# Rescheduling of four of the five engine streams in the pipelined cross-attention and group-norm kernel, with the output stage split into halves

A Trainium2 kernel in raw Bass, reviewed for correctness before it was run.

## The reference

~~~python
import numpy as np
import jax
import jax.numpy as jnp
def _softmax(x, axis=-1):
    return jax.nn.softmax(x, axis=axis)
def _gelu(x):
    return jax.nn.gelu(x, approximate=True)
def _silu(x):
    return jax.nn.silu(x)
def _sigmoid(x):
    return jax.nn.sigmoid(x)
def _layernorm(x, axis=-1, eps=1e-05):
    m = jnp.mean(x, axis=axis, keepdims=True)
    v = jnp.var(x, axis=axis, keepdims=True)
    return (x - m) / jnp.sqrt(v + eps)
def _scatter_add(tgt, idx, src, axis=0):
    return tgt.at[idx].add(src)
def _segment_sum(src, seg, n):
    return jax.ops.segment_sum(src, seg, n)
kernel_name = 'mk_xattn_seq_d1_seqx_r4_5ea32c'
def setup_inputs(seed: int=0):
    np.random.seed(seed)
    _w = jnp.asarray
    def _rec_inputs():
        import jax
        import jax.numpy as jnp
        _rk = jax.random.key(seed)
        x = -0.000125 + 0.9999 * jax.random.normal(jax.random.fold_in(_rk, 1), (32, 128, 1024), jnp.float32)
        _lenS = 128 - jax.random.randint(jax.random.fold_in(_rk, 7), (32,), 0, max(1, 128 // 4) + 1, jnp.int32)
        _lenS2 = 128 - jax.random.randint(jax.random.fold_in(_rk, 8), (32,), 0, max(1, 128 // 4) + 1, jnp.int32)
        _ctx_4096P = jax.random.normal(jax.random.fold_in(_rk, 11), (32, 16, 1024), jnp.float32)
        _ctx_4096c = jax.random.dirichlet(jax.random.fold_in(_rk, 511), 0.3 * jnp.ones((16,), jnp.float32), (32, 128))
        _ctx_4096t = jnp.einsum('bsk,bkd->bsd', _ctx_4096c, _ctx_4096P)
        _ctx_4096t = _ctx_4096t * jax.lax.rsqrt(jnp.mean(jnp.square(_ctx_4096t)) + 1e-12) * 0.953939
        ctx_4096 = -1.52775e-05 + 0.999936 * (_ctx_4096t + 0.3 * jax.random.normal(jax.random.fold_in(_rk, 611), (32, 128, 1024), jnp.float32))
        return (x, ctx_4096)
    x, ctx_4096 = _rec_inputs()
    def _L0_xattn_setup():
        import jax, jax.numpy as jnp
        import numpy as np
        NUM_HEADS = 8
        EPS = 1e-05
        def _conv1x1(W, b, t):
            return jnp.einsum('oc,bcl->bol', W, t) + b[None, :, None]
        key = jax.random.key(seed)
        ks = jax.random.split(key, 12)
        B, C, E, L = (16, 128, 128, 1024)
        s = lambda k, shape, sc=1.0: jax.random.normal(k, shape, dtype=jnp.float32) * sc
        return {'x': s(ks[0], (B, E, L)), 'y': s(ks[1], (B, C, L)), 'Wq': s(ks[2], (E, C), 0.02), 'bq': jnp.zeros((E,), jnp.float32), 'Wk': s(ks[3], (E, C), 0.02), 'bk': jnp.zeros((E,), jnp.float32), 'Wv': s(ks[4], (E, E), 0.02), 'bv': jnp.zeros((E,), jnp.float32), 'Wo': s(ks[5], (E, E), 0.02), 'bo': jnp.zeros((E,), jnp.float32), 'gn_w': jnp.ones((E,), jnp.float32), 'gn_b': jnp.zeros((E,), jnp.float32)}
    _L0_xattn_all = _L0_xattn_setup()
    _L0_xattn_in = {k: v for k, v in _L0_xattn_all.items() if k in ('Wq', 'bq', 'Wk', 'bk', 'Wv', 'bv', 'Wo', 'bo', 'gn_w', 'gn_b')}
    del _L0_xattn_all
    return {'x': x, 'ctx_4096': ctx_4096, 'L0_xattn_Wq': _L0_xattn_in['Wq'], 'L0_xattn_bq': _L0_xattn_in['bq'], 'L0_xattn_Wk': _L0_xattn_in['Wk'], 'L0_xattn_bk': _L0_xattn_in['bk'], 'L0_xattn_Wv': _L0_xattn_in['Wv'], 'L0_xattn_bv': _L0_xattn_in['bv'], 'L0_xattn_Wo': _L0_xattn_in['Wo'], 'L0_xattn_bo': _L0_xattn_in['bo'], 'L0_xattn_gn_w': _L0_xattn_in['gn_w'], 'L0_xattn_gn_b': _L0_xattn_in['gn_b']}
def reference(x, ctx_4096, L0_xattn_Wq, L0_xattn_bq, L0_xattn_Wk, L0_xattn_bk, L0_xattn_Wv, L0_xattn_bv, L0_xattn_Wo, L0_xattn_bo, L0_xattn_gn_w, L0_xattn_gn_b):
    import jax
    import jax.numpy as jnp
    def _L0_xattn_ref(x, y, Wq, bq, Wk, bk, Wv, bv, Wo, bo, gn_w, gn_b):
        import jax, jax.numpy as jnp
        import numpy as np
        NUM_HEADS = 8
        EPS = 1e-05
        def _conv1x1(W, b, t):
            return jnp.einsum('oc,bcl->bol', W, t) + b[None, :, None]
        B, E, Lx = x.shape
        H = NUM_HEADS
        Dh = E // H
        q = _conv1x1(Wq, bq, y).reshape(B, H, Dh, -1)
        k = _conv1x1(Wk, bk, y).reshape(B, H, Dh, -1)
        v = _conv1x1(Wv, bv, x).reshape(B, H, Dh, Lx)
        scores = jnp.einsum('bhdl,bhel->bhde', q, k) / jnp.sqrt(jnp.float32(E))
        attn = jax.nn.softmax(scores, axis=-1)
        out = jnp.einsum('bhde,bhel->bhdl', attn, v).reshape(B, E, Lx)
        o = _conv1x1(Wo, bo, out) + x
        mu = jnp.mean(o, axis=(1, 2), keepdims=True)
        var = jnp.var(o, axis=(1, 2), keepdims=True)
        o_hat = (o - mu) * jax.lax.rsqrt(var + EPS)
        return o_hat * gn_w[None, :, None] + gn_b[None, :, None]
    x = _L0_xattn_ref(x, ctx_4096, L0_xattn_Wq, L0_xattn_bq, L0_xattn_Wk, L0_xattn_bk, L0_xattn_Wv, L0_xattn_bv, L0_xattn_Wo, L0_xattn_bo, L0_xattn_gn_w, L0_xattn_gn_b)
    return x
_drawn_inputs = setup_inputs
def setup_inputs(seed=0):
    import zlib
    import numpy as np
    out = dict(_drawn_inputs(seed))
    spreads = {'L0_xattn_bq': (0.0, 0.575),
     'L0_xattn_bk': (0.0, 0.575),
     'L0_xattn_bv': (0.0, 0.678),
     'L0_xattn_bo': (0.0, 0.1),
     'L0_xattn_gn_w': (1.0, 0.2),
     'L0_xattn_gn_b': (0.0, 0.1)}
    factors = {'ctx_4096': 4.089, 'L0_xattn_Wq': 2.903, 'L0_xattn_Wk': 2.724}
    for name, (base, spread) in spreads.items():
        noise = np.random.default_rng([zlib.crc32(name.encode()), seed]).standard_normal(out[name].shape)
        drawn = base * np.exp(spread * noise) if base else spread * noise
        out[name] = jnp.asarray(drawn.astype(out[name].dtype))
    for name, factor in factors.items():
        out[name] = (out[name] * factor).astype(out[name].dtype)
    return out
~~~

## The kernel before

This version passed the check below.

~~~python
from contextlib import ExitStack
import concourse.bass as bass
from concourse import mybir
ALU = mybir.AluOpType
ACT = mybir.ActivationFunctionType
F32 = mybir.dt.float32
F32R = mybir.dt.float32r
HEADS = 8
EPS = 1e-5
OFF_HEAD = 1e30
SLOTS = 4
LAGS = 5
EARLY = 2
WARM_UP = 8
FILL = 1
def xattn_groupnorm_kernel(nc, x, yT, weights, biases, columns, out):
    B, E, L = x.shape
    C = yT.shape[2]
    P = 128
    assert E == P and C == P and L % (4 * P) == 0 and B % SLOTS == 0
    DH = E // HEADS
    CH = L // P
    HALF = L // 2
    HCH = CH // 2
    HL = 2 * C + 2
    SCALE = float(E) ** -0.5
    with ExitStack() as ctx:
        def sb(name, shape, dt=F32):
            return ctx.enter_context(nc.sbuf_tensor(name, shape, dt))
        def ps(name, shape, dt=F32):
            return ctx.enter_context(nc.psum_tensor(name, shape, dt))
        def sem(name):
            return ctx.enter_context(nc.semaphore(name))
        y_sb = sb("y_sb", [P, SLOTS, CH, C])
        x_sb = sb("x_sb", [P, SLOTS, L])
        out_sb = sb("out_sb", [P, SLOTS, L])
        hl_sb = sb("hl_sb", [P, SLOTS, CH, HL], F32R)
        lsuma = sb("lsuma", [P, CH // 4, C])
        lsumb = sb("lsumb", [P, CH // 4, C])
        lsum2 = sb("lsum2", [P, CH // 4, C])
        lsum = sb("lsum", [P, 2, C], F32R)
        b2_sb = sb("b2_sb", [P, 2, C], F32R)
        g_sb = sb("g_sb", [P, 2, C])
        s_sb = sb("s_sb", [P, 2])
        p_sb = sb("p_sb", [P, 2, E])
        sbk_sb = sb("sbk_sb", [P, 2, E])
        sc_sb = sb("sc_sb", [P, 2, E])
        a_sb = sb("a_sb", [P, 2, E])
        r_sb = sb("r_sb", [P, 2, E])
        m_sb = sb("m_sb", [P, 2, E + 1])
        smin = sb("smin", [P, 2])
        zsum = sb("zsum", [P, 2])
        zinv = sb("zinv", [P, 2])
        bn = sb("bn", [P, 2, 2, 6])
        mv = sb("mv", [P, 2, 2])
        colsum = sb("colsum", [P, 2])
        st_in = sb("st_in", [P, 2, 3])
        cp = sb("cp", [P, 2])
        nvar = sb("nvar", [P, 2])
        veps = sb("veps", [P, 2])
        rstd = sb("rstd", [P, 2])
        wshift = sb("wshift", [P, 2])
        gain = sb("gain", [P, 3])
        shift = sb("shift", [P, 3])
        w_in = sb("w_in", [P, 4, P])
        wkT, woT, wv = w_in[:, 1, :], w_in[:, 2, :], w_in[:, 3, :]
        wqT = sb("wqT", [P, P])
        ident = sb("ident", [P, P + 1])
        ident_r = sb("ident_r", [P, P], F32R)
        onesn = sb("onesn", [P, P])
        ones_r = sb("ones_r", [P, 2], F32R)
        mask = sb("mask", [P, HEADS, DH])
        diag = sb("diag", [P, 2, E])
        bqB = sb("bqB", [P, E])
        bkB = sb("bkB", [P, E])
        bq_col = sb("bq_col", [P, 1])
        k0 = sb("k0", [P, E])
        cols = sb("cols", [P, 6])
        bq_raw, bk_raw, bv, bo, gn_w, gn_b = cols[:, 0:1], cols[:, 1:2], cols[:, 2:3], cols[:, 3:4], cols[:, 4:5], cols[:, 5:6]
        nhalf = sb("nhalf", [P, 1])
        warm = sb("warm", [P, 1])
        g_ps = ps("g_ps", [P, 512])
        ps_ps = ps("ps_ps", [P, 4, P])
        rm_ps = ps("rm_ps", [P, 512])
        st_ps = ps("st_ps", [P, 512])
        o_ps = ps("o_ps", [P, 2, L])
        row_ps = rm_ps[:, 0:2 * E].rearrange("p (v e) -> p v e", v=2)
        p_ps, sc_ps, r_ps, m_ps = ps_ps[:, 0, :], ps_ps[:, 1, :], rm_ps[:, 0:P], rm_ps[:, 256:256 + E + 1]
        s_ps = g_ps[:, 2 * C:2 * C + 1]
        early_ps = st_ps[:, 4:4 + 2 * EARLY]
        o_last = [g_ps[:, :], ps_ps[:, :, :].rearrange("p a b -> p (a b)")]
        y_in = [sem(f"y_in{k}") for k in range(SLOTS)]
        x_in = [sem(f"x_in{k}") for k in range(SLOTS)]
        out_done = [sem(f"out_done{k}") for k in range(SLOTS)]
        w_loaded = sem("w_loaded")
        c_loaded = sem("c_loaded")
        const_pool = sem("const_pool")
        const_dve = sem("const_dve")
        rows_ready = sem("rows_ready")
        bq_copied = sem("bq_copied")
        bk_copied = sem("bk_copied")
        wq_scaled = sem("wq_scaled")
        k0_ready = sem("k0_ready")
        h_ready = sem("h_ready")
        l_ready = sem("l_ready")
        lsuma_ready = sem("lsuma_ready")
        lsumb_ready = sem("lsumb_ready")
        lsum2_ready = sem("lsum2_ready")
        lsum_ready = sem("lsum_ready")
        hl_ready = sem("hl_ready")
        b2_copied = sem("b2_copied")
        g_ready = sem("g_ready")
        g_copied = sem("g_copied")
        s_copied = sem("s_copied")
        p_ready = sem("p_ready")
        p_copied = sem("p_copied")
        sbk_ready = sem("sbk_ready")
        sc_ready = sem("sc_ready")
        smin_ready = sem("smin_ready")
        exp_done = sem("exp_done")
        zinv_ready = sem("zinv_ready")
        a_ready = sem("a_ready")
        r_ready = sem("r_ready")
        r_copied = sem("r_copied")
        m_ready = sem("m_ready")
        m_copied = sem("m_copied")
        o_ready = sem("o_ready")
        bn_done = sem("bn_done")
        mv_ready = sem("mv_ready")
        pivot_ready = sem("pivot_ready")
        dev_ready = sem("dev_ready")
        q_ready = sem("q_ready")
        st_ready = sem("st_ready")
        nvar_ready = sem("nvar_ready")
        veps_ready = sem("veps_ready")
        rstd_ready = sem("rstd_ready")
        wshift_ready = sem("wshift_ready")
        affine_ready = sem("affine_ready")
        affine_dve = sem("affine_dve")
        normed = sem("normed")
        normed_dve = sem("normed_dve")
        LAST = B - 1
        def live(b):
            return 0 <= b < B
        def loads(b):
            return 16 * (b // SLOTS + 1)
        def batch(dram, b):
            return dram[bass.ds(b, 1)].rearrange("a p l -> p (a l)")
        def half_of(half):
            return slice(half * HALF, (half + 1) * HALF)
        def o_half(b, half):
            return o_last[half] if b == LAST else o_ps[:, b % 2, half_of(half)]
        block = ctx.enter_context(nc.Block())
        @block.sync
        def _(sp):
            def load_y(b):
                if not live(b):
                    return
                if b >= SLOTS:
                    sp.wait_ge(l_ready, 2 * (b - SLOTS + 1))
                sp.dma_start(y_sb[:, b % SLOTS, :, :].rearrange("p j c -> p (j c)"),
                             yT[bass.ds(b, 1)].rearrange("a (p j) c -> p (a j c)", p=P)).then_inc(y_in[b % SLOTS], 16)
            def load_x(b):
                if not live(b):
                    return
                if b >= SLOTS:
                    sp.wait_ge(o_ready, 2 * (b - SLOTS + 1))
                sp.dma_start(x_sb[:, b % SLOTS, :], batch(x, b)).then_inc(x_in[b % SLOTS], 16)
            def store(b):
                if not live(b):
                    return
                if b == LAST:
                    sp.wait_ge(normed_dve, 1)
                    sp.dma_start(batch(out, b)[:, half_of(1)], out_sb[:, b % SLOTS, half_of(1)]).then_inc(out_done[b % SLOTS], 16)
                    return
                sp.wait_ge(normed, b + 1)
                sp.dma_start(batch(out, b), out_sb[:, b % SLOTS, :]).then_inc(out_done[b % SLOTS], 16)
            for b in range(SLOTS):
                load_y(b)
            for t in range(B + LAGS):
                if t >= 1:
                    load_y(t + SLOTS - 1)
                load_x(t)
                store(t - 5)
            for k in range(SLOTS):
                sp.wait_ge(out_done[k], 16 * (B // SLOTS + (k == LAST % SLOTS)))
        @block.gpsimd
        def _(pool):
            nc.gpsimd.memset(nhalf[:, :], -0.5).then_inc(const_pool, 1)
            nc.gpsimd.memset(ident[:, 0:P], 0.0).then_inc(const_pool, 1)
            nc.gpsimd.memset(mask[:, :, :], 0.0).then_inc(const_pool, 1)
            pool.wait_ge(const_pool, 3)
            nc.gpsimd.affine_select(out=ident[:, 0:P], in_=ident[:, 0:P], compare_op=ALU.not_equal, fill=1.0,
                                    base=0, pattern=[[-1, P]], channel_multiplier=1).then_inc(const_pool, 1)
            nc.gpsimd.affine_select(out=mask[:, :, :], in_=mask[:, :, :], compare_op=ALU.is_ge, fill=OFF_HEAD,
                                    base=0, pattern=[[-DH, HEADS], [0, DH]], channel_multiplier=1).then_inc(const_pool, 1)
            pool.wait_ge(const_pool, 5)
            nc.gpsimd.affine_select(out=mask[:, :, :], in_=mask[:, :, :], compare_op=ALU.is_ge, fill=OFF_HEAD,
                                    base=DH - 1, pattern=[[DH, HEADS], [0, DH]], channel_multiplier=-1).then_inc(const_pool, 1)
            def low(b, half):
                return hl_sb[:, b % SLOTS, half * HCH:(half + 1) * HCH, C:2 * C].bitcast(F32)
            def fold_first(b):
                if not EARLY <= b < B:
                    return
                n = b - EARLY
                pool.wait_ge(l_ready, 2 * b + 1)
                if n >= 1:
                    pool.wait_ge(lsum2_ready, n)
                part = low(b, 0)
                nc.gpsimd.tensor_tensor(lsuma[:, :, :], part[:, 0:HCH // 2, :], part[:, HCH // 2:HCH, :],
                                        ALU.add).then_inc(lsuma_ready, 1)
            def fold_second(b):
                if not EARLY <= b < B:
                    return
                n = b - EARLY
                pool.wait_ge(l_ready, 2 * b + 2)
                if n >= 1:
                    pool.wait_ge(lsum2_ready, n)
                part = low(b, 1)
                nc.gpsimd.tensor_tensor(lsumb[:, :, :], part[:, 0:HCH // 2, :], part[:, HCH // 2:HCH, :],
                                        ALU.add).then_inc(lsumb_ready, 1)
            def fold_sum(b):
                if not EARLY <= b < B:
                    return
                n = b - EARLY
                pool.wait_ge(lsuma_ready, n + 1)
                pool.wait_ge(lsumb_ready, n + 1)
                if n >= 1:
                    pool.wait_ge(lsum_ready, n)
                nc.gpsimd.tensor_tensor(lsum2[:, :, :], lsuma[:, :, :], lsumb[:, :, :], ALU.add).then_inc(lsum2_ready, 1)
            def fold_last(b):
                if not EARLY <= b < B:
                    return
                n = b - EARLY
                pool.wait_ge(lsum2_ready, n + 1)
                if n >= 2:
                    pool.wait_ge(g_ready, b - 1)
                nc.gpsimd.tensor_tensor(lsum[:, b % 2, :], lsum2[:, 0, :], lsum2[:, 1, :], ALU.add).then_inc(lsum_ready, 1)
            def inverse_deviation(b):
                if not live(b):
                    return
                pool.wait_ge(veps_ready, b + 1)
                if b >= 2:
                    pool.wait_ge(affine_ready, b - 1)
                nc.gpsimd.tensor_tensor(rstd[:, b % 2:b % 2 + 1], veps[:, b % 2:b % 2 + 1], nhalf[:, :], ALU.pow).then_inc(rstd_ready, 1)
            for t in range(B + LAGS):
                inverse_deviation(t - 5)
                fold_second(t - 1)
                fold_sum(t - 1)
                fold_last(t - 1)
                fold_first(t)
        @block.scalar
        def _(act):
            act.wait_ge(const_pool, 1)
            nc.scalar.activation(warm[:, :], nhalf[:, :], ACT.Exp)
            act.dma_start(cols[:, :], columns).then_inc(c_loaded, 16)
            act.dma_start(w_in[:, :, :].rearrange("p w c -> p (w c)"), weights).then_inc(w_loaded, 16)
            def round_half(b, half):
                if not live(b):
                    return
                if half == 0:
                    act.wait_ge(y_in[b % SLOTS], loads(b))
                    if b >= SLOTS:
                        act.wait_ge(g_ready, b - SLOTS + 1)
                chunks = slice(half * HCH, (half + 1) * HCH)
                nc.scalar.copy(hl_sb[:, b % SLOTS, chunks, 0:C], y_sb[:, b % SLOTS, chunks, :]).then_inc(h_ready, 1)
            def bias_rows():
                act.wait_ge(rows_ready, 1)
                nc.scalar.copy(bqB[:, :], row_ps[:, 0, :]).then_inc(bq_copied, 1)
                nc.scalar.copy(bkB[:, :], row_ps[:, 1, :]).then_inc(bk_copied, 1)
            def copy_cross(b):
                if not live(b):
                    return
                act.wait_ge(hl_ready, b + 1)
                if b >= 2:
                    act.wait_ge(g_copied, b - 1)
                nc.scalar.copy(b2_sb[:, b % 2, :], g_ps[:, C:2 * C]).then_inc(b2_copied, 1)
            def scale_bk(b):
                if not live(b):
                    return
                if b == 0:
                    act.wait_ge(bk_copied, 1)
                act.wait_ge(s_copied, b + 1)
                if b >= 2:
                    act.wait_ge(sc_ready, b - 1)
                nc.scalar.mul(sbk_sb[:, b % 2, :], bkB[:, :], s_sb[:, b % 2:b % 2 + 1]).then_inc(sbk_ready, 1)
            def exponential(b):
                if not live(b):
                    return
                act.wait_ge(smin_ready, b + 1)
                if b >= 2:
                    act.wait_ge(r_ready, b - 1)
                nc.scalar.activation(a_sb[:, b % 2, :], sc_sb[:, b % 2, :], ACT.Exp, bias=smin[:, b % 2:b % 2 + 1], scale=-1.0,
                                     accum_out=zsum[:, b % 2:b % 2 + 1]).then_inc(exp_done, 1)
            def normalise(b):
                if not live(b):
                    return
                act.wait_ge(zinv_ready, b + 1)
                nc.scalar.mul(a_sb[:, b % 2, :], a_sb[:, b % 2, :], zinv[:, b % 2:b % 2 + 1]).then_inc(a_ready, 1)
            def copy_r(b):
                if not live(b):
                    return
                act.wait_ge(r_ready, b + 1)
                if b >= 2:
                    act.wait_ge(m_ready, b - 1)
                nc.scalar.copy(r_sb[:, b % 2, :], r_ps).then_inc(r_copied, 1)
            def gain_and_shift(b):
                if not 0 <= b < LAST:
                    return
                if b == 0:
                    act.wait_ge(c_loaded, 16)
                act.wait_ge(rstd_ready, b + 1)
                nc.scalar.mul(gain[:, b % 2:b % 2 + 1], gn_w, rstd[:, b % 2:b % 2 + 1])
                act.wait_ge(wshift_ready, b + 1)
                nc.scalar.activation(shift[:, b % 2:b % 2 + 1], wshift[:, b % 2:b % 2 + 1], ACT.Identity,
                                     bias=gn_b, scale=rstd[:, b % 2:b % 2 + 1]).then_inc(affine_ready, 1)
            def output(b):
                if not live(b):
                    return
                if b >= SLOTS:
                    act.wait_ge(out_done[b % SLOTS], loads(b - SLOTS))
                if b == LAST:
                    act.wait_ge(affine_dve, 1)
                    nc.scalar.activation(out_sb[:, b % SLOTS, half_of(0)], o_half(b, 0), ACT.Identity,
                                         bias=shift[:, 2:3], scale=gain[:, 2:3]).then_inc(normed, 1)
                    act.wait_ge(normed, B)
                    act.dma_start(batch(out, b)[:, half_of(0)], out_sb[:, b % SLOTS, half_of(0)]).then_inc(out_done[b % SLOTS], 16)
                    return
                act.wait_ge(affine_ready, b + 1)
                nc.scalar.activation(out_sb[:, b % SLOTS, :], o_ps[:, b % 2, :], ACT.Identity,
                                     bias=shift[:, b % 2:b % 2 + 1], scale=gain[:, b % 2:b % 2 + 1]).then_inc(normed, 1)
            for t in range(B + LAGS):
                exponential(t - 3)
                normalise(t - 3)
                gain_and_shift(t - 5)
                scale_bk(t - 2)
                copy_r(t - 3)
                round_half(t, 0)
                output(t - 5)
                if t == 0:
                    round_half(0, 1)
                    bias_rows()
                if t == 1:
                    round_half(1, 1)
                copy_cross(t - 1)
                if t > 1:
                    round_half(t, 1)
        @block.vector
        def _(dve):
            nc.vector.memset(onesn[:, :], -1.0 / E).then_inc(const_dve, 1)
            nc.vector.memset(ones_r[:, :].bitcast(F32), 1.0).then_inc(const_dve, 1)
            nc.vector.memset(hl_sb[:, :, :, 2 * C:HL].bitcast(F32), 1.0).then_inc(const_dve, 1)
            dve.wait_ge(const_pool, 6)
            nc.vector.tensor_copy(ident_r[:, :], ident[:, 0:P]).then_inc(const_dve, 1)
            dve.wait_ge(c_loaded, 16)
            nc.vector.tensor_scalar(diag[:, 0, :], ident[:, 0:P], bq_raw, SCALE * E, ALU.mult, ALU.mult).then_inc(const_dve, 1)
            nc.vector.tensor_scalar(diag[:, 1, :], ident[:, 0:P], bk_raw, -float(E), ALU.mult, ALU.mult).then_inc(const_dve, 1)
            nc.vector.tensor_scalar(bq_col[:, :], bq_raw, -SCALE * L, None, ALU.mult).then_inc(const_dve, 1)
            def rest_half(b, half):
                if not live(b):
                    return
                chunks = slice(half * HCH, (half + 1) * HCH)
                dve.wait_ge(h_ready, 2 * b + 1 + half)
                nc.vector.tensor_tensor(hl_sb[:, b % SLOTS, chunks, C:2 * C], y_sb[:, b % SLOTS, chunks, :],
                                        hl_sb[:, b % SLOTS, chunks, 0:C].bitcast(F32), ALU.subtract).then_inc(l_ready, 1)
            def scale_wq():
                dve.wait_ge(w_loaded, 16)
                nc.vector.tensor_scalar(wqT[:, :], w_in[:, 0, :], -SCALE, None, ALU.mult).then_inc(wq_scaled, 1)
            def mask_and_bias():
                dve.wait_ge(bk_copied, 1)
                dve.wait_ge(const_dve, 7)
                nc.vector.scalar_tensor_tensor(out=k0[:, :], in0=bkB[:, :], scalar=bq_col[:, :],
                                               in1=mask[:, :, :].rearrange("p h d -> p (h d)"),
                                               op0=ALU.mult, op1=ALU.add).then_inc(k0_ready, 1)
            def add_gram(b):
                if not live(b):
                    return
                dve.wait_ge(g_ready, b + 1)
                if b >= 2:
                    dve.wait_ge(p_ready, b - 1)
                nc.vector.tensor_tensor(g_sb[:, b % 2, :], g_ps[:, 0:C], b2_sb[:, b % 2, :].bitcast(F32), ALU.add).then_inc(g_copied, 1)
            def copy_sum(b):
                if not live(b):
                    return
                dve.wait_ge(g_ready, b + 1)
                if b >= 2:
                    dve.wait_ge(sbk_ready, b - 1)
                if b < EARLY:
                    nc.vector.tensor_scalar(s_sb[:, b % 2:b % 2 + 1], s_ps, early_ps[:, 2 * b:2 * b + 1], None, ALU.add).then_inc(s_copied, 1)
                else:
                    nc.vector.tensor_copy(s_sb[:, b % 2:b % 2 + 1], s_ps).then_inc(s_copied, 1)
            def add_query_bias(b):
                if not live(b):
                    return
                if b == 0:
                    dve.wait_ge(bq_copied, 1)
                dve.wait_ge(s_copied, b + 1)
                dve.wait_ge(p_ready, b + 1)
                if b >= 2:
                    dve.wait_ge(sc_ready, b - 1)
                nc.vector.scalar_tensor_tensor(out=p_sb[:, b % 2, :], in0=bqB[:, :], scalar=s_sb[:, b % 2:b % 2 + 1],
                                               in1=p_ps, op0=ALU.mult, op1=ALU.add).then_inc(p_copied, 1)
            def minimum(b):
                if not live(b):
                    return
                if b == 0:
                    dve.wait_ge(k0_ready, 1)
                if b >= 2:
                    dve.wait_ge(exp_done, b - 1)
                dve.wait_ge(sc_ready, b + 1)
                nc.vector.tensor_tensor_reduce(out=sc_sb[:, b % 2, :], in0=sc_ps, in1=k0[:, :], scale=1.0,
                                               scalar=3e38, op0=ALU.add, op1=ALU.min,
                                               accum_out=smin[:, b % 2:b % 2 + 1]).then_inc(smin_ready, 1)
            def invert_sum(b):
                if not live(b):
                    return
                dve.wait_ge(exp_done, b + 1)
                nc.vector.reciprocal(zinv[:, b % 2:b % 2 + 1], zsum[:, b % 2:b % 2 + 1]).then_inc(zinv_ready, 1)
            def fold_matrix(b):
                if not live(b):
                    return
                dve.wait_ge(m_ready, b + 1)
                nc.vector.tensor_tensor_reduce(out=m_sb[:, b % 2, 0:E], in0=m_ps[:, 0:E], in1=ident[:, 0:P], scale=1.0,
                                               scalar=0.0, op0=ALU.add, op1=ALU.add, accum_out=colsum[:, b % 2:b % 2 + 1])
                nc.vector.tensor_tensor(m_sb[:, b % 2, E:E + 1], m_ps[:, E:E + 1], bo, ALU.add).then_inc(m_copied, 1)
            def pivot_column(b):
                if not live(b):
                    return
                dve.wait_ge(x_in[b % SLOTS], loads(b))
                dve.wait_ge(m_copied, b + 1)
                nc.vector.scalar_tensor_tensor(out=st_in[:, (b + 1) % 2, 2:3], in0=colsum[:, b % 2:b % 2 + 1],
                                               scalar=x_sb[:, b % SLOTS, 0:1], in1=m_sb[:, b % 2, E:E + 1],
                                               op0=ALU.mult, op1=ALU.add).then_inc(pivot_ready, 1)
            def statistics_of(b, half):
                if not live(b):
                    return
                dve.wait_ge(o_ready, 2 * b + 1 + half)
                nc.vector.bn_stats(bn[:, b % 2, half, :], o_half(b, half)).then_inc(bn_done, 1)
            def aggregate(b):
                if not live(b):
                    return
                dve.wait_ge(bn_done, 2 * b + 2)
                nc.vector.bn_aggr(mv[:, b % 2, :], bn[:, b % 2, :, :].rearrange("p a b -> p (a b)")).then_inc(mv_ready, 1)
            def deviation(b):
                if not live(b):
                    return
                dve.wait_ge(mv_ready, b + 1)
                nc.vector.tensor_tensor(st_in[:, b % 2, 0:1], mv[:, b % 2, 0:1], cp[:, b % 2:b % 2 + 1], ALU.add).then_inc(dev_ready, 1)
            def square(b):
                if not live(b):
                    return
                dve.wait_ge(dev_ready, b + 1)
                nc.vector.tensor_scalar(st_in[:, b % 2, 1:2], st_in[:, b % 2, 0:1], st_in[:, b % 2, 0:1], mv[:, b % 2, 1:2],
                                        ALU.mult, ALU.add).then_inc(q_ready, 1)
            def negative_variance(b):
                if not live(b):
                    return
                dve.wait_ge(st_ready, b + 2)
                nc.vector.tensor_scalar(nvar[:, b % 2:b % 2 + 1], st_ps[:, 0:1], st_ps[:, 0:1], st_ps[:, 1:2],
                                        ALU.mult, ALU.add).then_inc(nvar_ready, 1)
            def shift_by_pivot(b):
                if not live(b):
                    return
                dve.wait_ge(st_ready, b + 1)
                nc.vector.tensor_tensor(cp[:, b % 2:b % 2 + 1], m_sb[:, b % 2, E:E + 1], st_ps[:, 2:3], ALU.add)
            def weighted_shift(b):
                if not live(b):
                    return
                if b >= 2:
                    dve.wait_ge(affine_ready, b - 1)
                dve.wait_ge(st_ready, b + 2)
                nc.vector.scalar_tensor_tensor(out=wshift[:, b % 2:b % 2 + 1], in0=st_ps[:, 0:1], scalar=cp[:, b % 2:b % 2 + 1],
                                               in1=gn_w, op0=ALU.add, op1=ALU.mult).then_inc(wshift_ready, 1)
            def variance(b):
                if not live(b):
                    return
                dve.wait_ge(nvar_ready, b + 1)
                nc.vector.tensor_scalar(veps[:, b % 2:b % 2 + 1], nvar[:, b % 2:b % 2 + 1], -1.0, EPS,
                                        ALU.mult, ALU.add).then_inc(veps_ready, 1)
            def last_output():
                h = LAST % 2
                dve.wait_ge(rstd_ready, B)
                nc.vector.tensor_tensor(gain[:, 2:3], gn_w, rstd[:, h:h + 1], ALU.mult)
                dve.wait_ge(wshift_ready, B)
                nc.vector.scalar_tensor_tensor(out=shift[:, 2:3], in0=wshift[:, h:h + 1], scalar=rstd[:, h:h + 1],
                                               in1=gn_b, op0=ALU.mult, op1=ALU.add).then_inc(affine_dve, 1)
                dve.wait_ge(out_done[LAST % SLOTS], loads(LAST - SLOTS))
                dve.wait_ge(affine_dve, 1)
                nc.vector.tensor_scalar(out_sb[:, LAST % SLOTS, half_of(1)], o_half(LAST, 1), gain[:, 2:3],
                                        shift[:, 2:3], ALU.mult, ALU.add).then_inc(normed_dve, 1)
            for t in range(B + LAGS):
                copy_sum(t - 2)
                rest_half(t - 1, 1)
                statistics_of(t - 4, 0)
                statistics_of(t - 4, 1)
                add_query_bias(t - 2)
                aggregate(t - 4)
                deviation(t - 4)
                fold_matrix(t - 3)
                square(t - 4)
                pivot_column(t - 3)
                rest_half(t, 0)
                if t == 1:
                    scale_wq()
                if t == 2:
                    mask_and_bias()
                minimum(t - 2)
                negative_variance(t - 4)
                shift_by_pivot(t - 3)
                weighted_shift(t - 4)
                variance(t - 4)
                add_gram(t - 1)
                invert_sum(t - 2)
            last_output()
        @block.tensor
        def _(pe):
            def product(dst, lhsT, rhs, start=True, stop=True, **more):
                return nc.tensor.matmul(dst, lhsT, rhs, start=start, stop=stop, **more)
            def keep_busy(count):
                for _ in range(count):
                    product(o_ps[:, 1, 0:P], onesn[:, :], onesn[:, :])
            def gram(b, half):
                if not live(b):
                    return
                pe.wait_ge(l_ready, 2 * b + 1 + half)
                if half == 0 and b >= 1:
                    pe.wait_ge(g_copied, b)
                    pe.wait_ge(s_copied, b)
                for c in range(half * HCH, (half + 1) * HCH):
                    mm = product(g_ps[:, 0:HL], hl_sb[:, b % SLOTS, c, 0:C], hl_sb[:, b % SLOTS, c, :],
                                 start=(c == 0), stop=(c == CH - 1))
                if half == 1:
                    mm.then_inc(hl_ready, 1)
            def transpose_cross(b):
                if not live(b):
                    return
                pe.wait_ge(b2_copied, b + 1)
                transposed = product(g_ps[:, 0:C], b2_sb[:, b % 2, :], ident_r[:, :], start=False, skip_group_check=True)
                if b < EARLY:
                    for c in range(CH):
                        low = product(early_ps[:, 2 * b:2 * b + 2], hl_sb[:, b, c, C:2 * C], ones_r[:, :],
                                      start=(c == 0), stop=(c == CH - 1))
                    low.then_inc(g_ready, 1)
                else:
                    pe.wait_ge(lsum_ready, b - EARLY + 1)
                    product(g_ps[:, 2 * C:HL], lsum[:, b % 2, :], ones_r[:, :], start=False,
                            skip_group_check=True).then_inc(g_ready, 1)
            def query(b):
                if not live(b):
                    return
                if b == 0:
                    pe.wait_ge(wq_scaled, 1)
                pe.wait_ge(g_copied, b + 1)
                if b >= 1:
                    pe.wait_ge(smin_ready, b)
                product(p_ps, g_sb[:, b % 2, :], wqT[:, :]).then_inc(p_ready, 1)
            def scores(b):
                if not live(b):
                    return
                pe.wait_ge(p_copied, b + 1)
                pe.wait_ge(sbk_ready, b + 1)
                product(sc_ps, p_sb[:, b % 2, :], wkT, stop=False)
                product(sc_ps, wqT[:, :], sbk_sb[:, b % 2, :], start=False).then_inc(sc_ready, 1)
            def softmax_product(b):
                if not live(b):
                    return
                pe.wait_ge(a_ready, b + 1)
                if b >= 1:
                    pe.wait_ge(m_copied, b)
                product(r_ps, a_sb[:, b % 2, :], woT).then_inc(r_ready, 1)
            def value_product(b):
                if not live(b):
                    return
                pe.wait_ge(r_copied, b + 1)
                product(m_ps[:, 0:E], wv, r_sb[:, b % 2, :])
                product(m_ps[:, E:E + 1], r_sb[:, b % 2, :], bv).then_inc(m_ready, 1)
            def input_product(b, half):
                if not live(b):
                    return
                if half == 0:
                    pe.wait_ge(m_copied, b + 1)
                    pe.wait_ge(x_in[b % SLOTS], loads(b))
                    if 2 <= b < LAST:
                        pe.wait_ge(normed, b - 1)
                product(o_half(b, half), m_sb[:, b % 2, 0:E], x_sb[:, b % SLOTS, half_of(half)]).then_inc(o_ready, 1)
            def statistics(b):
                if live(b):
                    pe.wait_ge(q_ready, b + 1)
                if live(b + 1):
                    pe.wait_ge(pivot_ready, b + 2)
                if live(b) or live(b + 1):
                    part = slice(0 if live(b) else 2, 3 if live(b + 1) else 2)
                    product(st_ps[:, part], onesn[:, :], st_in[:, b % 2, part]).then_inc(st_ready, 1)
            pe.wait_ge(const_dve, 1)
            keep_busy(WARM_UP)
            pe.wait_ge(const_dve, 6)
            product(row_ps[:, :, :].rearrange("p v e -> p (v e)"), onesn[:, :],
                    diag[:, :, :].rearrange("p v e -> p (v e)")).then_inc(rows_ready, 1)
            for t in range(B + LAGS):
                input_product(t - 4, 0)
                input_product(t - 4, 1)
                softmax_product(t - 3)
                query(t - 2)
                gram(t - 1, 0)
                value_product(t - 3)
                gram(t - 1, 1)
                scores(t - 2)
                statistics(t - 4)
                transpose_cross(t - 1)
                if t == 1 or t == 2:
                    keep_busy(FILL)
_INS = ['x', 'ctx', 'weights', 'biases', 'columns']
_OUTS = [((32, 128, 1024), 'float32')]
def kernel(x, ctx_4096, L0_xattn_Wq, L0_xattn_bq, L0_xattn_Wk, L0_xattn_bk, L0_xattn_Wv, L0_xattn_bv,
           L0_xattn_Wo, L0_xattn_bo, L0_xattn_gn_w, L0_xattn_gn_b):
    import numpy as _np
    import concourse.bacc as _bacc
    from concourse import mybir as _mybir
    from concourse.bass_utils import run_bass_kernel_spmd as _run
    Wq, Wk, Wv, Wo = (_np.asarray(w) for w in (L0_xattn_Wq, L0_xattn_Wk, L0_xattn_Wv, L0_xattn_Wo))
    laid_out = {
        "x": _np.asarray(x),
        "ctx": _np.swapaxes(_np.asarray(ctx_4096), 1, 2),
        "weights": _np.concatenate([Wq.T, Wk.T, Wo.T, Wv], axis=1),
        "biases": _np.stack([_np.asarray(v) for v in (L0_xattn_bq, L0_xattn_bk)]),
        "columns": _np.stack([_np.asarray(v) for v in (L0_xattn_bq, L0_xattn_bk, L0_xattn_bv, L0_xattn_bo,
                                                       L0_xattn_gn_w, L0_xattn_gn_b)], axis=1),
    }
    nc = _bacc.Bacc("TRN2", target_bir_lowering=False, num_devices=1)
    arrays, args = {}, []
    for name in _INS:
        a = _np.ascontiguousarray(laid_out[name])
        arrays[f"in_{name}_dram"] = a
        args.append(nc.dram_tensor(f"in_{name}_dram", a.shape, _mybir.dt.from_np(a.dtype), kind="ExternalInput").ap())
    for i, (shape, dtype) in enumerate(_OUTS):
        dt = _mybir.dt.from_np(_np.dtype(dtype))
        args.append(nc.dram_tensor(f"out_{i}_dram", shape, dt, kind="ExternalOutput").ap())
    xattn_groupnorm_kernel(nc, *args)
    r = _run(nc, [arrays], core_ids=[0])
    got = tuple(r.results[0][f"out_{i}_dram"] for i in range(len(_OUTS)))
    return got[0]
~~~

## The change

The change reorders the trips of the pool, scalar, vector and tensor engines so that the work of neighbouring batches overlaps better. Rounding runs one trip ahead, the exponential moves to the end of the trip that produces its scores, `fold_second` and `fold_sum` on the pool move into the trip of their own batch, and the statistics tail moves one trip later. The final affine is split into two halves that count `normed` twice per batch. The tensor engine can then refill one half of `o_ps` while the scalar engine still reads the other half.

~~~diff
--- before.py
+++ after.py
@@ -172,9 +172,9 @@
                 if b == LAST:
                     sp.wait_ge(normed_dve, 1)
                     sp.dma_start(batch(out, b)[:, half_of(1)], out_sb[:, b % SLOTS, half_of(1)]).then_inc(out_done[b % SLOTS], 16)
                     return
-                sp.wait_ge(normed, b + 1)
+                sp.wait_ge(normed, 2 * b + 2)
                 sp.dma_start(batch(out, b), out_sb[:, b % SLOTS, :]).then_inc(out_done[b % SLOTS], 16)
             for b in range(SLOTS):
                 load_y(b)
             for t in range(B + LAGS):
@@ -244,12 +244,12 @@
                     pool.wait_ge(affine_ready, b - 1)
                 nc.gpsimd.tensor_tensor(rstd[:, b % 2:b % 2 + 1], veps[:, b % 2:b % 2 + 1], nhalf[:, :], ALU.pow).then_inc(rstd_ready, 1)
             for t in range(B + LAGS):
                 inverse_deviation(t - 5)
-                fold_second(t - 1)
-                fold_sum(t - 1)
+                fold_first(t)
                 fold_last(t - 1)
-                fold_first(t)
+                fold_second(t)
+                fold_sum(t)
         @block.scalar
         def _(act):
             act.wait_ge(const_pool, 1)
             nc.scalar.activation(warm[:, :], nhalf[:, :], ACT.Exp)
@@ -313,39 +313,36 @@
                 nc.scalar.mul(gain[:, b % 2:b % 2 + 1], gn_w, rstd[:, b % 2:b % 2 + 1])
                 act.wait_ge(wshift_ready, b + 1)
                 nc.scalar.activation(shift[:, b % 2:b % 2 + 1], wshift[:, b % 2:b % 2 + 1], ACT.Identity,
                                      bias=gn_b, scale=rstd[:, b % 2:b % 2 + 1]).then_inc(affine_ready, 1)
-            def output(b):
-                if not live(b):
-                    return
-                if b >= SLOTS:
+            def output(b, half):
+                if not live(b) or b == LAST and half == 1:
+                    return
+                if b >= SLOTS and half == 0:
                     act.wait_ge(out_done[b % SLOTS], loads(b - SLOTS))
                 if b == LAST:
                     act.wait_ge(affine_dve, 1)
-                    nc.scalar.activation(out_sb[:, b % SLOTS, half_of(0)], o_half(b, 0), ACT.Identity,
-                                         bias=shift[:, 2:3], scale=gain[:, 2:3]).then_inc(normed, 1)
-                    act.wait_ge(normed, B)
+                else:
+                    act.wait_ge(affine_ready, b + 1)
+                k = 2 if b == LAST else b % 2
+                nc.scalar.activation(out_sb[:, b % SLOTS, half_of(half)], o_half(b, half), ACT.Identity,
+                                     bias=shift[:, k:k + 1], scale=gain[:, k:k + 1]).then_inc(normed, 1)
+                if b == LAST:
+                    act.wait_ge(normed, 2 * LAST + 1)
                     act.dma_start(batch(out, b)[:, half_of(0)], out_sb[:, b % SLOTS, half_of(0)]).then_inc(out_done[b % SLOTS], 16)
-                    return
-                act.wait_ge(affine_ready, b + 1)
-                nc.scalar.activation(out_sb[:, b % SLOTS, :], o_ps[:, b % 2, :], ACT.Identity,
-                                     bias=shift[:, b % 2:b % 2 + 1], scale=gain[:, b % 2:b % 2 + 1]).then_inc(normed, 1)
-            for t in range(B + LAGS):
-                exponential(t - 3)
+            for t in range(-1, B + LAGS):
                 normalise(t - 3)
-                gain_and_shift(t - 5)
+                round_half(t + 1, 0)
                 scale_bk(t - 2)
                 copy_r(t - 3)
-                round_half(t, 0)
-                output(t - 5)
-                if t == 0:
-                    round_half(0, 1)
+                gain_and_shift(t - 5)
+                output(t - 5, 0)
+                copy_cross(t - 1)
+                output(t - 5, 1)
+                exponential(t - 2)
+                round_half(t + 1, 1)
+                if t == -1:
                     bias_rows()
-                if t == 1:
-                    round_half(1, 1)
-                copy_cross(t - 1)
-                if t > 1:
-                    round_half(t, 1)
         @block.vector
         def _(dve):
             nc.vector.memset(onesn[:, :], -1.0 / E).then_inc(const_dve, 1)
             nc.vector.memset(ones_r[:, :].bitcast(F32), 1.0).then_inc(const_dve, 1)
@@ -487,31 +484,31 @@
                 dve.wait_ge(out_done[LAST % SLOTS], loads(LAST - SLOTS))
                 dve.wait_ge(affine_dve, 1)
                 nc.vector.tensor_scalar(out_sb[:, LAST % SLOTS, half_of(1)], o_half(LAST, 1), gain[:, 2:3],
                                         shift[:, 2:3], ALU.mult, ALU.add).then_inc(normed_dve, 1)
-            for t in range(B + LAGS):
+            for t in range(B + LAGS + 1):
                 copy_sum(t - 2)
-                rest_half(t - 1, 1)
-                statistics_of(t - 4, 0)
-                statistics_of(t - 4, 1)
-                add_query_bias(t - 2)
-                aggregate(t - 4)
-                deviation(t - 4)
-                fold_matrix(t - 3)
-                square(t - 4)
-                pivot_column(t - 3)
-                rest_half(t, 0)
-                if t == 1:
-                    scale_wq()
+                invert_sum(t - 3)
                 if t == 2:
                     mask_and_bias()
+                rest_half(t, 0)
+                negative_variance(t - 5)
+                shift_by_pivot(t - 4)
+                variance(t - 5)
+                weighted_shift(t - 5)
+                rest_half(t, 1)
+                if t == 0:
+                    scale_wq()
+                statistics_of(t - 4, 0)
+                add_query_bias(t - 2)
+                statistics_of(t - 4, 1)
+                fold_matrix(t - 3)
+                aggregate(t - 4)
                 minimum(t - 2)
-                negative_variance(t - 4)
-                shift_by_pivot(t - 3)
-                weighted_shift(t - 4)
-                variance(t - 4)
+                deviation(t - 4)
                 add_gram(t - 1)
-                invert_sum(t - 2)
+                pivot_column(t - 3)
+                square(t - 4)
             last_output()
         @block.tensor
         def _(pe):
             def product(dst, lhsT, rhs, start=True, stop=True, **more):
@@ -579,10 +576,10 @@
                     return
                 if half == 0:
                     pe.wait_ge(m_copied, b + 1)
                     pe.wait_ge(x_in[b % SLOTS], loads(b))
-                    if 2 <= b < LAST:
-                        pe.wait_ge(normed, b - 1)
+                if 2 <= b < LAST:
+                    pe.wait_ge(normed, 2 * (b - 2) + 1 + half)
                 product(o_half(b, half), m_sb[:, b % 2, 0:E], x_sb[:, b % SLOTS, half_of(half)]).then_inc(o_ready, 1)
             def statistics(b):
                 if live(b):
                     pe.wait_ge(q_ready, b + 1)
@@ -595,18 +592,18 @@
             keep_busy(WARM_UP)
             pe.wait_ge(const_dve, 6)
             product(row_ps[:, :, :].rearrange("p v e -> p (v e)"), onesn[:, :],
                     diag[:, :, :].rearrange("p v e -> p (v e)")).then_inc(rows_ready, 1)
-            for t in range(B + LAGS):
+            for t in range(B + LAGS + 1):
                 input_product(t - 4, 0)
+                query(t - 2)
+                statistics(t - 5)
                 input_product(t - 4, 1)
                 softmax_product(t - 3)
-                query(t - 2)
                 gram(t - 1, 0)
+                gram(t - 1, 1)
                 value_product(t - 3)
-                gram(t - 1, 1)
                 scores(t - 2)
-                statistics(t - 4)
                 transpose_cross(t - 1)
                 if t == 1 or t == 2:
                     keep_busy(FILL)
 _INS = ['x', 'ctx', 'weights', 'biases', 'columns']
~~~

## The check

The check is the build for the chip, then a run in the instruction-level simulator with its race detector on. The run must end, and the outputs must be finite and agree with the reference within bounds. The ways it can end:

A. it passes
B. a data race: two accesses to the same memory (SBUF, PSUM or DRAM) that nothing orders, a PSUM bank conflict among them
C. a semaphore race: a wait that different increments can meet, or an increment or clear that is not ordered with a wait and can change what the wait sees
D. deadlock or hang: instructions wait on each other for ever, whether the build finds the cycle, the simulator stops, or the run times out
E. NaN or inf turns up in an output or on the way
F. wrong values: finite, but they differ from the reference by more than the check allows
G. a read of memory that was never written or still holds another tile's data, or an access out of bounds
H. the build refuses the kernel: no space, an operand or instruction that the hardware rules do not allow, or a check of the builder such as low-precision accumulation
I. the chip stops the program with an error

## The review, before the run

**Counts.** `output(b, half)` raises `normed` to 2b+1 and then 2b+2.
- The store waits for `2 * b + 2`.
- `input_product` waits for `2 * (b - 2) + 1 + half`, which is exactly the output of the same half two batches earlier.
- For LAST = 31 one half is counted: 62 + 1 = 63 = `2 * LAST + 1`.
- `out_done[3]` gets seven full stores plus two halves, and the final wait is 16·9.
- `st_ready` reaches 33, with `statistics(31)` at trip 36, inside `range(B + LAGS + 1)`.

**Deadlock.** At trip t, PE needs `m_copied`, `g_copied`, `smin_ready`, `q_ready` and `pivot_ready` from DVE trip t-1. It also needs `normed` from ACT trip t-1.
- Within a trip, `copy_sum` and `invert_sum` come first on DVE, and `normalise` comes first on ACT.
- Pool's `fold_last(t-1)` needs `rest_half(t, 0)` and `variance(t-5)`. Both precede anything on DVE that needs `transpose_cross(t-1)`.
- ACT at trip -1 needs only loads and the row product, and the row product needs only constants and the load behind `c_loaded`. No cycle was found.

**PSUM.** Each half of `o_ps` is one 2 KiB bank, so writing half 0 beside a read of half 1 is allowed under the bank × quadrant rule in the Trainium skill's "PSUM — Partial Sum Buffer".
- `st_ps`: `statistics(b+1)` waits for `square(b+1)`, which follows all reads of batch b's statistics on DVE.
- `rm_ps`, `ps_ps` and `g_ps` keep their waits on `m_copied`, `r_copied`, `smin_ready`, `g_copied` and `s_copied`. The LAST reuse of `g_ps` and `ps_ps` follows `m_copied` 32.

**SBUF reuse found safe.**
- `x_sb`: `load_x(b)` waits for `input_product(b-4, 1)`. `statistics(b-5)` now sits just before that product and waits for `pivot_column(b-4)`.
- `hl_sb`: `g_ready` covers PE, and through `lsum_ready` it covers the pool reads.
- `lsuma`, `lsumb`, `lsum2`, `lsum`: each has its own wait, and `fold_last(t - 1)` precedes `fold_sum(t)`.
- `a_sb`, `zsum`, `zinv`, `sc_sb`, `st_in`, `wshift`, `rstd`: ordered by explicit waits or by earlier DVE waits.

**Least trusted: `veps`.** It has two columns. DVE `variance(b)` writes column b%2, and Pool `inverse_deviation(b)` reads it in `ALU.pow`. `variance` waits only for `nvar_ready`, so nothing in it protects the pool's read of batch b-2.

The old order ran `weighted_shift(b)` first. Its `dve.wait_ge(affine_ready, b - 1)` implies `gain_and_shift(b-2)`, hence `rstd_ready`, hence the finished pool read. The new order is `variance(t - 5)` and then `weighted_shift(t - 5)`, so that cover comes too late. The preceding `weighted_shift(b-1)` proves only batch b-3.

For b = 2..30 another path remains. `statistics_of(b, 0)` waits for `input_product(b, 0)`, which waits for `normed` of batch b-2, which follows `rstd_ready` for b-2.

For b = 31 that path is missing, because the `normed` wait is under `if 2 <= b < LAST`. The latest facts DVE holds before `variance(31)` are these:
- `affine_ready` ≥ 29 from `weighted_shift(30)`, which is `gain_and_shift(28)`.
- `m_ready` 32, through `copy_r(31)`, which ACT issues before `gain_and_shift(29)`.
- `normed` ≥ 58 through PE, which is batch 28.
- `lsum_ready` ≥ 30, which is `fold_last(31)` in pool trip 32, after `inverse_deviation(27)`.

None implies `inverse_deviation(29)`, which reads `veps[:, 1:2]`. `variance(31)` writes the same column. The two are about two trips apart in time, so the values should come out right. Formally, though, the write and the read are unordered. A detector that follows the exact increment each wait needs will report this. One that credits a wait with later increments already seen could miss it.

**Numerics and build.** The arithmetic, shapes, dtypes and allocations are unchanged. The split activation uses the same gain and shift columns.

Chances: A 0.22, B 0.70, C 0.02, D 0.03, E 0.00, F 0.01, G 0.01, H 0.01, I 0.00.

Forecast: B

## The result

The version failed with a data race.

~~~text
RaceCondition: Single-core race (core 0)
WRITE(veps) without proper synchronization with prior op READ(veps) which is Pool instruction #161, but this WRITE is only synchronized with Pool instructions through #160.
Prior Instruction I-728 :  PL TensorTensor wait:S[affine_ready]>=28 out=[dt.float32@rstd_set+1:[[2, 128], [1, 1]]] in=[dt.float32@veps_set+1:[[2, 128], [1, 1]], dt.float32@nhalf_set:[[1, 128], [1, 1]]] op=AluOpType.pow  update:S[rstd_ready]++1
Current Instruction I-3002 : DVE TensorScalarPtr wait:S[nvar_ready]>=32 out=[dt.float32@veps_set+1:[[2, 128], [1, 1]]] in=[dt.float32@nvar_set+1:[[2, 128], [1, 1]], -1, 0.00001] op0=AluOpType.mult reverse0=False op1=AluOpType.add reverse1=False apply_transpose=False is_tensor_scalar_addr=False is_scalar_tensor_tensor=False is_tensor_tensor_scan=False negate_second_output=False  update:S[veps_ready]++1
~~~

## The repair

A later version passed the same check. Against the failing version:

~~~diff
--- before.py
+++ after.py
@@ -471,6 +471,8 @@
             def variance(b):
                 if not live(b):
                     return
+                if b >= 2:
+                    dve.wait_ge(rstd_ready, b - 1)
                 dve.wait_ge(nvar_ready, b + 1)
                 nc.vector.tensor_scalar(veps[:, b % 2:b % 2 + 1], nvar[:, b % 2:b % 2 + 1], -1.0, EPS,
                                         ALU.mult, ALU.add).then_inc(veps_ready, 1)
~~~

## Why

**The two instructions.** The reported read is `inverse_deviation` with `wait:S[affine_ready]>=28`. The line `pool.wait_ge(affine_ready, b - 1)` makes that b = 29. The reported write is `variance` with `wait:S[nvar_ready]>=32`. The line `dve.wait_ge(nvar_ready, b + 1)` makes that b = 31. Both batches are odd, so both use column `b % 2` = 1 of `veps`, which the message prints as `veps_set+1`. The Pool engine reads the column for batch 29 and the vector engine overwrites it for batch 31.

**What used to order them.** `variance` itself waits only for `nvar_ready`, which counts vector instructions and says nothing about the Pool engine. In the old trip, `weighted_shift(t - 4)` stood before `variance(t - 4)`. For b = 31 its `dve.wait_ge(affine_ready, b - 1)` asks for 30. The thirtieth increment comes from `gain_and_shift(29)`, which waits for `rstd_ready` 30, which `inverse_deviation(29)` raises. So the read was finished before the write.

**What the change did.** The new trip runs `variance(t - 5)` and then `weighted_shift(t - 5)`, so that wait now follows the write. The last `affine_ready` wait before `variance(31)` is in `weighted_shift(30)`, and it asks for 29. That proves `inverse_deviation(28)` and no more.

**Why it fails only at the last batch.** For b = 2..30, `statistics_of(b, 0)` waits for `input_product(b, 0)`. That product waits for `normed` at `2 * (b - 2) + 1`, hence for `output(b - 2, 0)`, `affine_ready` and `rstd_ready` of batch b-2.

Batch 31 writes the spare banks in `o_last`, so `if 2 <= b < LAST` leaves the wait out. The largest `normed` the tensor engine waits for is 58, which is batch 28. The route through `m_ready` 32 reaches the scalar engine only as far as `copy_r(31)`. That stands before `gain_and_shift(29)` in trip 34 of the scalar loop.

**The number #160.** The last fold is `fold_last(31)` in Pool trip 32. From trip 33 on, each Pool trip holds only `inverse_deviation`. The Pool compute instruction just before `inverse_deviation(29)` is therefore `inverse_deviation(28)`. That fits a write ordered after #160 and not after #161. How the tool numbers Pool instructions is not shown, so this match rests on code order.

**The repair.** It adds two lines to `variance`: `if b >= 2:` and `dve.wait_ge(rstd_ready, b - 1)`. `inverse_deviation(b - 2)` raises `rstd_ready` to b-1 when it completes. For b = 31 the wait is for 30, which is exactly the read in the message.

This is a cure: the writer now waits for the reader's own completion. For b = 2..30 the wait repeats an order that already holds. These are the only lines that differ, and the repaired version passed. The other parts of the rescheduling, such as the split `output` and the Pool and tensor orders, therefore needed no repair under this check.

Putting `weighted_shift` back before `variance` should also restore the order, by the argument above; not run.

**Not settled.** In program order the read and the write are two trips apart, trip 34 and trip 36. Whether a run would ever see the overwritten value is not shown.

## On a chip

The hazard is real but narrow: nothing stops the vector engine from overwriting the column, yet the Pool engine would have to fall about two trips behind, and then batch 29 would be scaled by batch 31's variance with no error raised. This rests on the code and on the Trainium skill's overview, "Trainium Architecture — The Big Picture", which says the engines run independently and synchronise only through semaphores; no chip run is shown.

## The review in hindsight

The review named the fault and the letter. The deciding step was to ask what each writer's own waits prove: "`variance` waits only for `nvar_ready`, so nothing in it protects the pool's read of batch b-2". It then looked for the borrowed cover, found it in `weighted_shift`, and saw that the new order puts that wait after the write.

It did not stop at the general case. It found the second path through `normed` for b = 2..30, and then saw that the guard `if 2 <= b < LAST` removes that path for batch 31. Its conclusion from the latest facts held before `variance(31)` agrees with the message: `inverse_deviation(29)` is not covered, and #160 fits `inverse_deviation(28)` by code order.

It left open whether a detector might credit a wait with later increments already seen. This detector reported the pair in this run; how it credits a wait is not shown.

## What to carry to other kernels

When instructions on one engine are reordered, list for each write into a reused buffer the wait that proves the old reader has finished, and check that it still stands before the write. A wait placed in a neighbouring function for another buffer may have been the only cover. Repeat the check for the first and last batches, where guards such as `if 2 <= b < LAST` remove waits that the middle batches rely on. The direct remedy is for the writer to wait on the reader's own completion semaphore.
